# A change to a kernel

A Trainium2 kernel in raw Bass. Each change is traced through the code before it is run; then its result is given, and at the end why.

## The inputs

From the reference program:

~~~python
kernel_name = 'mk_adaln_attn_ffn_d1_seqx_r8_93ae92'
~~~

The reference program's inputs, by name, type and shape:

~~~text
x: float32 [128, 32, 128]
itok_B_0_2: int32 [128]
itok_B_0_63: int32 [128]
L0_cond_W1: float32 [128, 32]
L0_cond_b1: float32 [32]
L0_cond_v: float32 [32]
L0_attn_W_kv_down: float32 [128, 128]
L0_attn_W_k_up: float32 [128, 128]
L0_attn_W_v_up: float32 [128, 128]
L0_attn_W_q: float32 [128, 128]
L0_attn_W_q_rope: float32 [128, 32]
L0_attn_W_k_rope: float32 [128, 32]
L0_attn_W_o: float32 [128, 128]
L0_cond2_W: float32 [64, 128, 128]
L0_cond2_b: float32 [64, 128]
L0_ffn_gate_w: float32 [64, 128]
L0_ffn_gate_bias: float32 [64]
L0_ffn_We_gate: float32 [64, 128, 64]
L0_ffn_We_up: float32 [64, 128, 64]
L0_ffn_We_down: float32 [64, 64, 128]
L0_ffn_Ws_gate: float32 [128, 64]
L0_ffn_Ws_up: float32 [128, 64]
L0_ffn_Ws_down: float32 [64, 128]
~~~

## The kernel

This version passes the check below. Parts that the changes do not touch are left out, as marked.

~~~python
import numpy as np
import concourse.bass as bass
from concourse import mybir
from concourse.alu_op_type import AluOpType as ALU
from contextlib import ExitStack
F32 = mybir.dt.float32
F32R = mybir.dt.float32r
I32 = mybir.dt.int32
ACT = mybir.ActivationFunctionType
AX = mybir.AxisListType.X
P = 128
D = 128
SEQ = 32
NSEQ = 128
HEADS, HD = 16, 8
ROPE = 32
TOK = 512
NBLK = NSEQ * SEQ // TOK
TILES = TOK // P
# ... lines 20 to 22 left out
E, F = 64, 64
GROUPS, PER_GROUP, TOP_GROUPS, TOP_K = 8, 8, 4, 8
ROUTE_SCALE = 2.5
NPAIR = E // 2
UNITS = NPAIR + 1
ATT_SCALE = 1.0 / float(np.sqrt(HD + ROPE))
MASKED = -1.0e30
HG = 4
NG = HEADS // HG
VC = HD + 1
W_COLS, W_TOTAL = {}, 0
# ... lines 34 to 66 left out
def adaln_attention_moe(nc, x_tok, x_feat, prompt, cats, cond_w, cond_b, weights, consts, gate_bias,
                        we_gate, we_up, we_down, ws_gu, ws_down, out):
    ctx = ExitStack()
    with ctx:
        def sb(name, shape, dt=F32):
            return ctx.enter_context(nc.sbuf_tensor(name, shape, dt))
# ... lines 73 to 78 left out
        with ExitStack() as early:
            def sb_early(name, shape):
                return early.enter_context(nc.sbuf_tensor(name, shape, F32))
            wg_raw, wu_raw = sb_early("wg_raw", [P, UNITS, P]), sb_early("wu_raw", [P, NPAIR, P])
            wd_raw = sb_early("wd_raw", [P, UNITS, D])
            x_early = sb_early("x_early", [P, 6, TOK])
            pick = sb_early("pick", [P, 2, 2, P])
            stats = sb_early("stats", [P, 8, NSEQ // SPT])
        wg_lo, wu_lo = sb("wg_lo", [P, UNITS, P], F32R), sb("wu_lo", [P, NPAIR, P], F32R)
        wd_lo = sb("wd_lo", [P, UNITS, D], F32R)
        hid_hi, hid_lo = sb("hid_hi", [P, 3, TOK], F32R), sb("hid_lo", [P, 3, TOK], F32R)
# ... lines 90 to 95 stand in the diff
        gbias = sb("gbias", [P, E])
        cat_row = sb("cat_row", [CATS, NSEQ], I32)
        cat_bias = sb("cat_bias", [P, NSEQ])
        xf = sb("xf", [P, TOK])
        s_t = sb("s_t", [P, NG, TILES * HG * SEQ])
        small = sb("small", [P, 16])
        h_feat = sb("h_feat", [P, TOK])
        q_sb = sb("q_sb", [P, TOK])
        k_blk = sb("k_blk", [P, HG, TOK])
# ... lines 105 to 115 left out
        x2_next = sb("x2_next", [P, TOK])
        c2_tok = att[:, :, :, :].rearrange("p t h d -> p (t h d)")
        c2 = sb("c2", [P, TOK])
        score = sb("score", [P, TILES, E])
        biased = sb("biased", [P, TILES, E])
        rt = sb("rt", [P, 3, TILES * E])
# ... lines 122 to 129 stand in the diff
        act_w = sb("act_w", [P, NH, TOK])
        hid = sb("hid", [P, NH, TOK])
        y = sb("y", [P, TOK])
        xf_in = [x_early[:, i, :] for i in range(4)] + [cwb[:, i, :] for i in range(4)]
        xt_in = [x_early[:, 4, :], x_early[:, 5, :]] + [xf[:, :]] * (NBLK - 2)
        q_first = x_early[:, 0:NG, :]
        wcat_first = wd_raw[:, NPAIR - SPB:NPAIR, :]
        pool_pt = sb("pool_pt", [P, TILES, SPT, SEQ])
        pool_p = sb("pool_p", [P, NBLK * TILES, SEQ])
        tiles32 = "p a (n l) -> p (a n) l"
        sel = act_w[:, 0:2, :].rearrange(tiles32, l=SEQ)
        pool_act = [s_t[:, 0, :], s_t[:, 1, :], rt[:, :, :].rearrange("p a n -> p (a n)")]
        pt_i = best[:, :, :].rearrange("p a n -> p (a n)")[:, 0:NSEQ // SPT].bitcast(I32)
        cat_table = c2[0:CATS, 0:D]
        onehot = c2[0:CATS, D:D + NSEQ]
        cw_dram = nc.dram_tensor("cw_scratch", [E, NSEQ * SEQ], F32).ap()
        banks = ctx.enter_context(nc.psum_tensor("banks", [P, 8, 512], F32))
# ... lines 147 to 152 stand in the diff
                ws_in split_hi split_lo setup fold_ps folded cat_ps cat_read hidden_ps tanh_done score_ps pool_sub pool_exp
# ... lines 154 to 160 stand in the diff
            S[name] = sem(name)
        w_in = [sem(f"w_in{i}") for i in range(3 * (NPAIR // 4))]
        cwb_in = [S[f"cwb_in{i}"] for i in range(4)]
        AHEAD = 5
        STEPS = 33
        EXPS = 10
        LENT = EXPS - AHEAD + 1
# ... lines 168 to 170 left out
        def steps_in(p, b, last=False):
# ... lines 172 to 174 left out
        def pipeline(unit):
            for b in range(NBLK):
                following = b + 1 if b + 1 < NBLK else None
                for p in range(UNITS):
                    unit(b, p, b % 2, following, b == NBLK - 2, b > 0)
        def opening(blk):
            return isinstance(blk, int) and blk == 0
        def gate_bank(p):
            return A0 if p == LENT else U[0] if p == NPAIR else G[p % 2]
        def up_bank(p):
            return A2 if p == LENT else U[p % 2]
        def wait(eng, name, value):
            if not (isinstance(value, int) and value <= 0):
# ... lines 188 to 196 stand in the diff
        ROUTE_HALF = {23: 1, 24: 3, 25: 5, 26: 8, 27: 10, 28: 12, 29: 14}
        WARM_BLANK = 8
        WARM = {12: 1, 13: 1, 14: 1, 15: 1}
        def half_tile(i):
            k, m = divmod(i, 3)
            part = slice(4 * k, 4 * k + 4)
            return tuple(a[:, part, :].rearrange("p a b -> p (a b)")
                         for a in ((wg_hi, wg_lo, wg_raw), (wu_hi, wu_lo, wu_raw), (wd_hi, wd_lo, wd_raw))[m])
        block = ctx.enter_context(nc.Block())
        @block.sync
# ... lines 207 to 217 stand in the diff
            def weight_load(i):
                k, m = divmod(i, 3)
                src = (we_gate, we_up, we_down)[m][:, bass.ts(k, TOK)]
                sp.dma_start(half_tile(i)[2], src).then_inc(w_in[i], 16)
            def token_load(i, name):
                sp.dma_start(xt_in[i].rearrange("p (t d) -> p t d", d=D), x_tok[:, bass.ts(i, TILES), :])\
                    .then_inc(S[name], 16)
            kinds = []
            def attention_loads(p, blk):
                if p == 0:
                    wait(sp, "x2_ready", blk)
                    if blk >= 2:
                        sp.wait_ge(S["pooled_ps"], blk + 1)
                    sp.sem_inc(S["load_turn"], 1)
                    sp.dma_start(xf[:, :], x_feat[:, bass.ds(blk * TOK, TOK)]).then_inc(S["res_in"], 16)
                elif p == 7 and blk >= 2:
                    sp.wait_ge(S["rope_summed"], blk + 1)
                    sp.dma_start(k_rope[:, :], rope_sum[ROPE:2 * ROPE, :]).then_inc(S["krope_in"], 16)
                elif p in range(9, 13):
                    if p == 9:
                        kinds.clear()
                    for s in range(4 * (p - 9), 4 * (p - 9) + 4):
                        kinds.append(sp.value_load(cat_row[0:1, bass.ds(blk * SPB + s, 1)], min_val=0, max_val=CATS - 1))
                elif p in range(13, 17):
                    if p == 13 and not opening(blk):
                        sp.wait_ge(S["score_tile_ps"], blk * TILES + TILES)
                    for s in range(4 * (p - 13), 4 * (p - 13) + 4):
                        sp.dma_start((wcat_first if opening(blk) else wcat)[:, s, :], cond_w[bass.ds(kinds[s] * D, D), :]).then_inc(S["wcat_in"], 16)
                elif p == 21 and 0 < blk < NBLK - 1:
# ... lines 247 to 254 stand in the diff
            attention_loads(0, 0)
            for i in range(6, 14):
                weight_load(i)
            for p in range(AHEAD):
                attention_loads(p, 1)
            def unit_loads(b, p, par, following, last, prev):
                for step, blk in steps_in(p, following, last):
                    attention_loads(step, blk)
                if p < NPAIR and (prev or p >= 2):
                    sp.wait_ge(S["weighted"], b * NPAIR + (NPAIR + p - NCW + 1))
                    if p == (0 if prev else 2):
                        sp.sem_inc(S["load_turn"], 1)
                        sp.wait_ge(S["c2tok_ps"], b + 1)
                        sp.wait_ge(S["cw_stored"], (b + 1) * 32)
                    sp.sem_inc(S["load_turn"], 1)
                    src = cw_dram[2 * p:2 * p + 2, bass.ds(b * TOK, TOK)].unsqueeze(0).to_broadcast([F, 2, TOK])
                    sp.dma_start(cwb[:, p % NCW, :], src).then_inc(cwb_in[p % NCW], 16)
                if not prev and 2 <= p < 12:
                    if p == 2:
                        sp.wait_ge(S["c2tok_ps"], 1)
                    weight_load(p + 12)
                elif not prev and p == 12:
                    sp.dma_start(wg_raw[:, NPAIR, :], ws_gu).then_inc(S["ws_in"], 16)
                    sp.dma_start(wd_raw[0:F, NPAIR, :], ws_down).then_inc(S["ws_in"], 16)
            pipeline(unit_loads)
            sp.wait_ge(S["y_free"], 16 * NBLK + 16)
        @block.scalar
        def _(act):
            def turned_probs(t, blk):
                act.wait_ge(S["probT_ps"], blk * TILES + t + 1)
                if t >= 2:
                    act.wait_ge(S["av_ps"], blk * TILES + t - 1)
                nc.scalar.copy(pt_sb[:, t % 2, :], ((U[0], A1)[t % 2] if opening(blk) else A1)[:, :]).then_inc(S["probT_ready"], 1)
            def key_masks(heads, blk):
                act.wait_ge(S["k_again_ps" if opening(blk) else "k_ps"], 1 if opening(blk) else blk + 1)
                wait(act, "score_tile_ps", blk * TILES)
                for h in heads:
                    nc.scalar.mul(k_blk[:, h, :], (G[1] if opening(blk) else A1)[:, :], C["head_of_group"][:, h:h + 1]).then_inc(S["k_ready"], 1)
            def pooled_out(i):
# ... lines 294 to 298 left out
                nc.scalar.copy(h_feat[:, :], (A0 if i == 0 else G[1] if i == 1 else A1)[:, :]).then_inc(S["pooled_ready"], 1)
            def attention_step(p, blk):
# ... lines 301 to 311 left out
                elif 5 <= p < 9:
# ... lines 313 to 315 left out
                    for r in range(HG):
                        src = A0[32 * s:32 * s + 32, :].rearrange("p (t c r d) -> p t c r d", t=TILES, c=NG, r=HG)
                        dst = v_blk[32 * r:32 * r + 32, :, s, :, r * VC:r * VC + HD]
                        last = nc.scalar.copy(dst, src[:, :, :, r, :])
                    last.then_inc(S["v_ready"], 1)
                elif p == EXPS and opening(blk):
                    for t in range(TILES):
                        act.wait_ge(S["sub_tile"], t + 1)
                        nc.scalar.activation(s_t[:, t, :], s_t[:, t, :], ACT.Exp, scale=ATT_SCALE)\
                            .then_inc(S["prob_tile"], 1)
# ... lines 326 to 328 left out
                elif p == EXPS:
                    for t in range(TILES):
                        act.wait_ge(S["sub_tile"], blk * TILES + t + 1)
                        nc.scalar.activation(s_t[:, t, :], s_t[:, t, :], ACT.Exp, scale=ATT_SCALE)\
                            .then_inc(S["prob_tile"], 1)
# ... lines 334 to 337 left out
                elif p == 17:
                    act.wait_ge(S["attT_ps"], blk + 1)
                    nc.scalar.copy((y if opening(blk) else att_feat)[:, :], A1[:, :]).then_inc(S["attT_ready"], 1)
                elif p == 19:
                    act.wait_ge(S["c2tok_ps"], blk + 1)
                    nc.scalar.copy(c2_tok, A1[:, :]).then_inc(S["c2tok_ready"], 1)
# ... lines 344 to 353 left out
                elif p == CWT:
                    act.wait_ge(S["cwT_ps"], blk + 1)
                    wait(act, "cw_stored", blk * 32)
                    nc.scalar.copy(cw_feat[:, :], (Y if opening(blk) else A0)[:, 0:TOK // 2]).then_inc(S["cwT_ready"], 1)
                elif p == CWT + 1:
                    dst = cw_dram[:, bass.ds(blk * TOK, TOK)].rearrange("e (u two n) -> e u two n", two=2, n=P)
# ... lines 360 to 363 left out
            def round_input(blk, par):
                if not opening(blk):
                    act.wait_ge(S["gate_done"], (blk - 1) * UNITS + 1)
                act.wait_ge(S["c2_ready"], blk + 1)
                nc.scalar.copy(c_hi[par][:, :], c2[:, :]).then_inc(S["c_hi_ready"], 1)
            def split(i):
                if i < NSPLIT:
                    act.wait_ge(w_in[i], 16)
                    hi, lo, raw = half_tile(i)
                    nc.scalar.copy(hi, raw).then_inc(S["split_hi"], 1)
                else:
# ... lines 375 to 380 stand in the diff
            def pool_hidden(g):
                act.wait_ge(S["hidden_ps"], g + 1)
                n = P * (POOLED[g][1] - POOLED[g][0])
                nc.scalar.activation(pool_act[g][:, 0:n], (A0, G[0], U[1])[g][:, 0:n], ACT.Tanh, bias=W["b1"])\
                    .then_inc(S["tanh_done"], 1)
            def pool_exp(g):
# ... lines 387 to 398 stand in the diff
            pool_exp(0)
            act.wait_ge(S["proj_in"], 16)
            act.wait_ge(S["fold_ps"], 1)
            nc.scalar.copy(k_w[:, :], A2[:, 0:D])
            nc.scalar.copy(v_w[:, :], A2[:, D:2 * D])
            for i in range(2):
                nc.scalar.copy(rope_w[:, 2 * ROPE * i:2 * ROPE * i + ROPE], W["qr"][:, bass.ts(i, ROPE)])
                last = nc.scalar.copy(rope_w[:, 2 * ROPE * i + ROPE:2 * ROPE * (i + 1)],
# ... lines 407 to 415 stand in the diff
            for p in range(CWT):
                attention_step(p, 0)
                if p == 8:
# ... lines 419 to 423 left out
                elif p == 17:
                    act.wait_ge(S["cat_ps"], 1)
                    nc.scalar.copy(cat_bias[:, :], Y[:, P:2 * P]).then_inc(S["cat_read"], 1)
# ... lines 427 to 437 left out
            attention_step(1, 1)
            for i in range(8, BEFORE_UNITS):
                split(i)
            def silu(b, p):
                act.wait_ge(S["gate_done"], b * UNITS + p + 1)
                if p < NPAIR:
                    dst = act_w[:, p, :] if b == 0 and p < 2 else gate_bank(p)[:, :]
                    nc.scalar.activation(dst, gate_bank(p)[:, :], ACT.Silu).then_inc(S["silu_done"], 1)
                else:
                    act.wait_ge(S["hid_ready"], b * UNITS + p - NH + 1)
                    nc.scalar.activation(act_w[0:F, p % NH, :], gate_bank(p)[0:F, :], ACT.Silu)\
                        .then_inc(S["silu_done"], 1)
            def rounded(b, p):
                act.wait_ge(S["hid_ready"], b * UNITS + p + 1)
                n = P if p < NPAIR else F
                nc.scalar.copy(hid_hi[0:n, p % NH, :], hid[0:n, p % NH, :]).then_inc(S["hi_ready"], 1)
            def unit(b, p, par, following, last, prev):
                steps = steps_in(p, following, last)
                lent = following is not None and p in (LENT, LENT + 1)
                silu(b, p)
                if p == 1 and not prev:
                    attention_step(CWT, 0)
                    attention_step(CWT + 1, 0)
                if not lent:
                    if p > 0:
                        rounded(b, p - 1)
                    elif prev:
                        rounded(b - 1, UNITS - 1)
                for step, blk in steps:
                    attention_step(step, blk)
                    if step == ROUND:
                        round_input(blk, 1 - par)
                if lent and p == LENT + 1:
                    rounded(b, p - 1)
                if p == Y_STORED and prev:
                    act.wait_ge(S["y_ready"], b + 1)
                    act.dma_start(out[:, bass.ds(b * TOK - TOK, TOK)], y[:, :]).then_inc(S["y_free"], 16)
                if not prev and p in SPLITS:
                    split(SPLITS[p])
                if p == X2_MOVED:
                    act.wait_ge(S["y_free"], b * 16 + 16)
                    nc.scalar.copy(y[:, :], x2_next[:, :]).then_inc(S["x2_moved"], 1)
            pipeline(unit)
            rounded(NBLK - 1, UNITS - 1)
            act.wait_ge(S["y_ready"], NBLK + 1)
            act.dma_start(out[:, bass.ts(NBLK - 1, TOK)], y[:, :]).then_inc(S["y_free"], 16)
        @block.gpsimd
        def _(pool):
            def rope_add(blk):
                pool.wait_ge(S["rot_ready"], blk + 1)
                nc.gpsimd.tensor_add(rope_sum[:, :], rot[:, 0, :], rot[:, 1, :]).then_inc(S["rope_summed"], 1)
            def attention_step(p, blk):
                if 6 <= p < 10:
                    t = p - 6
                    pool.wait_ge(S["biased_tile"], blk * TILES + t + 1)
                    s = s_t[:, t, :].rearrange("p (h k) -> p h k", k=SEQ)
                    nc.gpsimd.tensor_sub(s, s, head_max[:, t, :].unsqueeze(2).to_broadcast([P, TILES * HG, SEQ]))\
                        .then_inc(S["sub_tile"], 1)
# ... lines 496 to 499 left out
            def split(i):
# ... lines 501 to 504 left out
                else:
                    nc.gpsimd.tensor_sub(wg_lo[:, NPAIR, :], wg_raw[:, NPAIR, :], wg_hi[:, NPAIR, :].bitcast(F32))
                    nc.gpsimd.tensor_sub(wd_lo[0:F, NPAIR, :], wd_raw[0:F, NPAIR, :],
                                         wd_hi[0:F, NPAIR, :].bitcast(F32)).then_inc(S["split_lo"], 1)
# ... lines 509 to 516 left out
            pool.wait_ge(S["consts_in"], 16)
# ... lines 518 to 535 left out
            def unit(b, p, par, following, last, prev):
                pool.wait_ge(S["hi_ready"], b * UNITS + p + 1)
                n = P if p < NPAIR else F
                nc.gpsimd.tensor_sub(hid_lo[0:n, p % NH, :], hid[0:n, p % NH, :],
                                     hid_hi[0:n, p % NH, :].bitcast(F32)).then_inc(S["lo_ready"], 1)
                if not prev and p in SPLITS:
                    split(SPLITS[p])
                for step, blk in steps_in(p, following, last):
                    if step == 1:
                        rope_add(blk)
                    attention_step(step, blk)
            pipeline(unit)
        @block.vector
        def _(dve):
            steps = [0]
            def chain(ins, blk):
                steps[0] += 1
                ins.then_inc(S["dve_chain"], 1)
                dve.wait_ge(S["dve_chain"], blk * CHAIN + steps[0])
            def rotate(blk):
                ps = G[0] if blk == 1 else A0
# ... lines 557 to 563 left out
                last.then_inc(S["rot_ready"], 1)
            def after_chain(blk):
                dve.wait_ge(S["dve_chain"], blk * CHAIN + steps[0])
# ... lines 567 to 569 left out
            def attention_step(p, blk):
                if p == 0:
                    steps[0] = 0
                elif 1 <= p < 5:
# ... lines 574 to 578 left out
                    if h < 2 or blk >= 2:
                        nc.vector.tensor_scalar(k_blk[:, h, :], A1[:, :], C["head_of_group"][:, h:h + 1], None, ALU.mult)\
                            .then_inc(S["k_ready"], 1)
# ... lines 582 to 586 left out
                elif 6 <= p < 10:
# ... lines 588 to 590 left out
                    dve.wait_ge(S["score_tile_ps"], blk * TILES + t + 1)
                    if opening(blk):
                        s = s_t[:, t, :].rearrange("p (h k) -> p h k", k=SEQ)
                        ps = first_scores[t].rearrange("p (h k) -> p h k", k=SEQ)
                        bias = rope_mask[:, t, :].unsqueeze(1).to_broadcast([P, HEADS, SEQ])
                    else:
# ... lines 597 to 603 stand in the diff
                    t = p - 13
                    if 0 < blk < NBLK - 1:
                        spread_part(blk + 1, t)
                    ps = (A0, A2)[t % 2][:, 0:HEADS * VC].rearrange("p (h m) -> p h m", m=VC)
                    dve.wait_ge(S["av_ps"], blk * TILES + t + 1)
                    chain(nc.vector.reciprocal(rden[:, t, :], ps[:, :, HD]), blk)
                    nc.vector.tensor_mul(att[:, t, :, :], ps[:, :, 0:HD],
                                         rden[:, t, :].unsqueeze(2).to_broadcast([P, HEADS, HD]))\
                        .then_inc(S["att_ready"], 1)
# ... lines 613 to 715 left out
            def pool_scores(g):
                n = SEQ * TILES * (POOLED[g][1] - POOLED[g][0])
                part = tiles_of(pool_p, g)
                dve.wait_ge(S["score_ps"], g + 1)
                setup(nc.vector.scalar_tensor_tensor(
                    part, tiles_of(sel, g), MASKED, (A1, U[0], U[0])[g][:, 0:n].rearrange("p (n l) -> p n l", l=SEQ),
                    ALU.mult, ALU.add))
                setup(nc.vector.tensor_reduce(tiles_of(largest, g), part, AX, ALU.max))
                nc.vector.tensor_sub(part, part, over_row(largest, g)).then_inc(S["pool_sub"], 1)
# ... lines 725 to 732 left out
            def spread_part(i, s):
# ... lines 734 to 736 left out
                nc.vector.transpose(pool_pt[rows, :, s, :], pool_p[rows, bass.ts(i, TILES), :]).then_inc(S["pool_spread"], 1)
# ... lines 738 to 741 left out
            dve.sem_inc(S["weighted"], NPAIR)
# ... lines 743 to 748 left out
            dve.wait_ge(S["consts_in"], 16)
# ... lines 750 to 755 left out
            pool_scores(0)
            setup(nc.vector.tensor_scalar(count[0], is_kind[0], C["count"][:, 0:1], C["count"][:, 2:3], ALU.mult, ALU.add))
            setup(nc.vector.scalar_tensor_tensor(count[1], is_kind[1], C["count"][:, 1:2], count[0], ALU.mult, ALU.add))
            pool_weights(0)
            dve.wait_ge(S["pt_blank"], 1)
            spread(0)
            dve.wait_ge(S["cats_in"], 48)
# ... lines 763 to 769 stand in the diff
            rotate(0)
# ... lines 771 to 777 stand in the diff
                elif p == 18:
                    pool_scores(2)
                elif p == 20:
                    rotate(1)
                    rest_of_input(0, 0)
                    dve.wait_ge(S["rot_ready"], 2)
                    dve.wait_ge(S["rope_score_ps"], 1)
                    nc.vector.tensor_add(rope_sum[:, :], rot[:, 0, :], rot[:, 1, :]).then_inc(S["rope_summed"], 1)
                    keys_moved(1)
            attention_step(0, 1)
            attention_step(5, 1)
            def total(blk):
                dve.wait_ge(S["down_done"], blk * UNITS + UNITS)
                dve.wait_ge(S["x2_moved"], blk + 1)
                nc.vector.tensor_add(y[:, :], Y[:, :], y[:, :]).then_inc(S["y_ready"], 1)
            def unit(b, p, par, following, last, prev):
# ... lines 794 to 809 stand in the diff
                if p < NPAIR:
                    dve.wait_ge(S["up_done"], b * NPAIR + p + 1)
                    dve.wait_ge(S["weighted"], (b + 1) * NPAIR + p + 1)
# ... lines 813 to 820 stand in the diff
                for step, blk in now:
                    if step == 0:
                        rotate(blk)
# ... lines 824 to 829 stand in the diff
        def _(pe):
            def mm(dst, lhsT, rhs, **k):
                k.setdefault("start", True)
                k.setdefault("stop", True)
                return nc.tensor.matmul(dst, lhsT, rhs, **k)
            def first_products(blk):
                if opening(blk):
                    pe.wait_ge(S["folded"], 1)
                    pe.wait_ge(S["pool_sub"], 1)
# ... lines 839 to 842 left out
                mm(A1[:, :], k_w[:, :], h_feat[:, :]).then_inc(S["k_ps"], 1)
                if opening(blk):
                    mm(G[1][:, :], k_w[:, :], h_feat[:, :]).then_inc(S["k_again_ps"], 1)
            def value_products(blk):
                pe.wait_ge(S["rot_ready"], blk + 1)
# ... lines 848 to 850 left out
            def attention_step(p, blk):
# ... lines 852 to 869 left out
                elif p == 6 and opening(blk):
                    pe.wait_ge(S["rope_mask_ready"], 1)
                    pe.wait_ge(S["k_ready"], HG)
                    pe.wait_ge(S["tanh_done"], 2)
                    for t in range(TILES):
                        for g in range(NG):
                            for r in range(SPT):
                                tok = bass.ts(t * SPT + r, SEQ)
                                last = mm(first_scores[t][32 * r:32 * r + 32, bass.ts(g, P)], q_first[:, g, tok], k_blk[:, :, tok])
                        last.then_inc(S["score_tile_ps"], 1)
                elif p in (6, 8) and not opening(blk):
                    pair = (p - 6, p - 5)
# ... lines 882 to 889 stand in the diff
                            rows = slice(32 * g, 32 * g + 32)
                            last = mm((A2, A1)[g % 2][32 * r:32 * r + 32, bass.ts(t, P)], q_sb[rows, bass.ts(s, SEQ)],
                                      k_blk[rows, :, bass.ts(s, SEQ)], tile_position=(32 * g, 32 * r))
                    last.then_inc(S["score_tile_ps"], 2)
                if 12 <= p < 16:
                    t = p - 12
                    pe.wait_ge(S["prob_tile"], t + 1 if opening(blk) else blk * NG + NG)
                    if opening(blk):
                        pe.wait_ge(S["pool_sub" if t % 2 == 0 else "biased_tile"], 2)
                        if t >= 2:
                            pe.wait_ge(S["probT_ready"], t - 1)
# ... lines 901 to 907 stand in the diff
                    last.then_inc(S["probT_ps"], 1)
                if 13 <= p < 17:
                    t = p - 13
                    pe.wait_ge(S["probT_ready"], blk * TILES + t + 1)
                    if t == 0:
                        if opening(blk):
                            pe.wait_ge(S["v_ready"], TILES)
                        else:
                            pe.wait_ge(S["weighted"], blk * NPAIR + LENT + 1)
                    elif t == 1 and opening(blk):
                        pe.wait_ge(S["biased_tile"], 1)
                    elif t == 1:
                        pe.wait_ge(S["hid_ready"], (blk - 1) * UNITS + LENT + 1)
                    elif t >= 2:
                        pe.wait_ge(S["att_ready"], blk * TILES + t - 1)
# ... lines 923 to 926 left out
                    last.then_inc(S["av_ps"], 1)
                elif p == 17:
                    pe.wait_ge(S["att_ready"], blk * TILES + TILES)
# ... lines 930 to 932 left out
                    last.then_inc(S["attT_ps"], 1)
                elif p == 18:
                    pe.wait_ge(S["attT_ready"], blk + 1)
# ... lines 936 to 965 left out
            def warm(n, dst=U[1]):
                for _ in range(n):
                    mm(dst[:, 0:P], C["ident"], C["ident"])
            def pool_hidden(g):
                first, last = POOLED[g]
                pe.wait_ge(S[f"x_in{g}"], 16 * (last - first))
# ... lines 972 to 976 left out
            def pool_scores(g):
                n = POOLED[g][1] - POOLED[g][0]
                pe.wait_ge(S["tanh_done"], g + 1)
                dst = (A1, U[0], U[0])[g][:, 0:P * n].rearrange("p (i t l) -> p i t l", t=TILES, l=SEQ)
                hidden = pool_act[g][:, 0:P * n].rearrange("p (i n) -> p i n", n=P)
                for t in range(TILES):
                    for s in range(SPT):
                        last = mm(dst[32 * s:32 * s + 32, :, t, :], vrep[:, t, :], hidden[:, :, bass.ts(s, SEQ)])
                last.then_inc(S["score_ps"], 1)
            def pool_out(i):
                pe.wait_ge(S["pool_spread"], SPT * (i + 1))
                if i == 0:
                    pe.wait_ge(S["xt_in0"], 16)
                elif i == 1:
                    pe.wait_ge(S["xt_in1"], 16)
                    pe.wait_ge(S["biased_tile"], TILES)
                else:
                    pe.wait_ge(S["xt_in"], 16 * (i - 1))
                    pe.wait_ge(S["c2tok_ready"], i)
                dst = A0 if i == 0 else G[1] if i == 1 else A1
                for t in range(TILES):
                    last = mm(dst[:, bass.ts(t, P)], xt_in[i][:, bass.ts(t, D)], pool_pt[:, t, :, :].rearrange("p s j -> p (s j)"))
                last.then_inc(S["pooled_ps"], 1)
            pe.wait_ge(S["cond_in"], 16)
            pe.wait_ge(S["consts_in"], 16)
            pool_hidden(0)
            warm(2)
            pe.wait_ge(S["vrep_ready"], 1)
            pool_scores(0)
            pe.wait_ge(S["proj_in"], 16)
            first, width = W_COLS["k"][0], 2 * D + 2 * ROPE
# ... lines 1008 to 1018 stand in the diff
                if p == 6:
                    pool_hidden(2)
                elif p == 16:
                    pool_scores(2)
                elif p == 9:
                    pe.wait_ge(S["onehot_ready"], 1)
                    mm(Y[:, P:2 * P], cat_table, onehot).then_inc(S["cat_ps"], 1)
                elif p == 18:
                    pool_out(1)
                elif p == 19:
                    pe.wait_ge(S["pooled_ready"], 2)
                    mm(G[0][:, :], rope_w[:, :], h_feat[:, :]).then_inc(S["rope_ps"], 1)
                elif p == 21:
                    mm(A1[:, :], k_w[:, :], h_feat[:, :]).then_inc(S["k_ps"], 1)
                    pe.wait_ge(S["tanh_gate"], 1)
                    mm(A2[:, :], W["q"], h_feat[:, :]).then_inc(S["q_ps"], 1)
                if p >= 9:
# ... lines 1036 to 1048 stand in the diff
            def three(dst, w_hi, w_lo, m_hi, m_lo, first, final):
                mm(dst, w_hi, m_hi, start=first, stop=False)
                mm(dst, w_lo, m_hi, start=False, stop=False)
                return mm(dst, w_hi, m_lo, start=False, stop=final)
            def down(b, p):
                n = P if p < NPAIR else F
                pe.wait_ge(S["lo_ready"], b * UNITS + p + 1)
                if b == 0 and p % 4 == 0:
                    pe.wait_ge(S["split_lo"], 3 * (p // 4) + 3 if p < NPAIR else NSPLIT + 1)
                if p == 0:
                    if b == 0:
                        pe.wait_ge(S["weighted"], NPAIR + 1)
# ... lines 1061 to 1072 stand in the diff
                    if following is not None:
# ... lines 1074 to 1104 stand in the diff
            pipeline(unit)
            for p in range(UNITS - NH, UNITS):
                down(NBLK - 1, p)
def kernel(x, itok_B_0_2, itok_B_0_63, L0_cond_W1, L0_cond_b1, L0_cond_v, L0_attn_W_kv_down, L0_attn_W_k_up,
# ... lines 1109 to 1152 left out
~~~

## The check

Each version is built for the chip and then run in the instruction-level simulator with its race detector on. The run must end, and the outputs must be finite and agree with the reference within bounds. A version can fail by a data race, a semaphore race, a deadlock, NaN or inf, wrong values, a read of memory that it has not written, or a refusal by the build. The simulator fills memory that was never written with NaN and refuses most reads of bytes that still belong to an earlier tile.

## Change 1, to the kernel above

~~~diff
--- before.py
+++ after.py
@@ -90,6 +90,7 @@
         c_hi1, c_lo1 = sb("c_hi1", [P, TOK], F32R), sb("c_lo1", [P, TOK], F32R)
         wg_hi, wu_hi = sb("wg_hi", [P, UNITS, P], F32R), sb("wu_hi", [P, NPAIR, P], F32R)
         wd_hi = sb("wd_hi", [P, UNITS, D], F32R)
+        c_hi0, c_lo0 = sb("c_hi0", [P, TOK], F32R), sb("c_lo0", [P, TOK], F32R)
         k_w, v_w = sb("k_w", [P, D]), sb("v_w", [P, D])
         rope_w = sb("rope_w", [P, P])
         vrep = sb("vrep", [P, TILES, SEQ])
@@ -122,8 +123,7 @@
         best = sb("best", [P, TILES, 8])
         cw = sb("cw", [P, TILES, E])
         cw_feat = sb("cw_feat", [2 * E, TOK // 2])
-        c_hi = [sb("c_hi0", [P, TOK], F32R), c_hi1]
-        c_lo = [sb("c_lo0", [P, TOK], F32R), c_lo1]
+        c_hi, c_lo = [c_hi0, c_hi1], [c_lo0, c_lo1]
         NCW = 4
         NH = 3
         cwb = sb("cwb", [P, NCW, TOK])
@@ -147,6 +147,7 @@
         A0, A1, A2, G0, G1, U0, U1, Y = [banks[:, i, :] for i in range(8)]
         G, U = [G0, G1], [U0, U1]
         first_scores = [A2, A1, G0, G1]
+        first_bank = [Y, A1]
         S = {}
         for name in """cond_in consts_in proj_in prompt_in cats_in x_in0 x_in1 x_in2 xt_in0 xt_in1 xt_in blank pt_blank
                 vrep_ready onehot_ready pool_chain pool_spread
@@ -154,7 +155,7 @@
                 pool_prob pooled_ps pooled_ready
                 cwb_ps pick_ready res_in krope_in krope_ready wcat_in cw_stored y_free cwb_in0 cwb_in1 cwb_in2 cwb_in3
                 q_ps rope_ps k_ps k_again_ps q_ready rot_ready rope_summed k_ready v_ps v_ready rope_score_ps rope_mask_ready
-                score_tile_ps biased_tile sub_tile prob_tile probT_ps probT_ready av_ps att_ready attT_ps attT_ready
+                score_tile_ps score_read biased_tile sub_tile prob_tile probT_ps probT_ready av_ps att_ready attT_ps attT_ready
                 wo_ps x2_ready c2tok_ps c2tok_ready c2_ps c2_ready gate_ps tanh_gate score_ready biased_ready cw_ready cwT_ps cwT_ready
                 dve_chain c_hi_ready c_lo_ready x2_moved gate_done silu_done up_done weighted hid_ready hi_ready
                 lo_ready down_done y_ready load_turn""".split():
@@ -188,9 +189,9 @@
                 eng.wait_ge(S[name], value)
         POOLED = [(0, 1), (1, 4), (4, 8)]
         NSPLIT = 24
-        BEFORE_UNITS = 10
-        SPLITS = {4: 10, **{p: p + 5 for p in range(6, 17)}, 26: 22, 27: 23, 28: 24}
-        CHAIN = 25
+        BEFORE_UNITS = 8
+        SPLITS = {1: 8, 4: 9, **{p: p + 4 for p in range(6, 17)}, 25: 21, 26: 22, 27: 23, 28: 24}
+        CHAIN = 21
         CWT = 31
         ROUND, LOW = 22, 30
         ROUTE_FULL = {22: [0], 23: [2], 24: [4], 25: [6, 7], 26: [9], 27: [11], 28: [13], 29: [15]}
@@ -207,11 +208,12 @@
         def _(sp):
             cond = W_COLS["kvT"][0]
             sp.dma_start(w[:, 0:cond], weights[:, 0:cond]).then_inc(S["cond_in"], 16)
-            sp.dma_start(c[:, :], consts).then_inc(S["consts_in"], 16)
+            sp.dma_start(xf_in[0], x_feat[:, bass.ts(0, TOK)]).then_inc(S["x_in0"], 16)
             sp.dma_start(pt_i, prompt).then_inc(S["prompt_in"], 16)
-            sp.dma_start(xf_in[0], x_feat[:, bass.ts(0, TOK)]).then_inc(S["x_in0"], 16)
             sp.dma_start(w[:, cond:], weights[:, cond:]).then_inc(S["proj_in"], 16)
             sp.dma_start(xt_in[0].rearrange("p (t d) -> p t d", d=D), x_tok[:, 0:TILES, :]).then_inc(S["xt_in0"], 16)
+            for i in range(1, 4):
+                sp.dma_start(xf_in[i], x_feat[:, bass.ts(i, TOK)]).then_inc(S["x_in1"], 16)
             sp.dma_start(cat_row[:, :], cats.to_broadcast([CATS, NSEQ])).then_inc(S["cats_in"], 16)
             sp.dma_start(cat_table, cond_b).then_inc(S["cats_in"], 16)
             sp.dma_start(gbias[:, :], gate_bias.to_broadcast([P, E])).then_inc(S["cats_in"], 16)
@@ -247,8 +249,11 @@
                     sp.wait_ge(S["x2_ready"], blk + 1)
                     sp.sem_inc(S["load_turn"], 1)
                     token_load(blk + 1, "xt_in")
-            for i in range(3):
+            for i in range(4, NBLK):
+                sp.dma_start(xf_in[i], x_feat[:, bass.ts(i, TOK)]).then_inc(S["x_in2"], 16)
+            for i in range(6):
                 weight_load(i)
+            token_load(1, "xt_in1")
             sp.wait_ge(S["cats_in"], 48)
             for p in range(9, 17):
                 attention_loads(p, 0)
@@ -375,6 +380,7 @@
                     act.wait_ge(S["ws_in"], 32)
                     nc.scalar.copy(wg_hi[:, NPAIR, :], wg_raw[:, NPAIR, :])
                     nc.scalar.copy(wd_hi[0:F, NPAIR, :], wd_raw[0:F, NPAIR, :]).then_inc(S["split_hi"], 1)
+            act.dma_start(c[:, :], consts).then_inc(S["consts_in"], 16)
             act.sem_inc(S["y_free"], 16)
             act.wait_ge(S["blank"], 1)
             nc.scalar.activation(small[:, :], small[:, :], ACT.Tanh).then_inc(S["blank"], 1)
@@ -387,12 +393,6 @@
                 act.wait_ge(S["pool_sub"], g + 1)
                 part = pool_p[:, TILES * POOLED[g][0]:TILES * POOLED[g][1], :]
                 nc.scalar.activation(part, part, ACT.Exp).then_inc(S["pool_exp"], 1)
-            def weight_load(i):
-                k, m = divmod(i, 3)
-                src = (we_gate, we_up, we_down)[m][:, bass.ts(k, TOK)]
-                act.dma_start(half_tile(i)[2], src).then_inc(w_in[i], 16)
-            for i in range(1, NBLK):
-                act.dma_start(xf_in[i], x_feat[:, bass.ts(i, TOK)]).then_inc(S["x_in1" if i < 4 else "x_in2"], 16)
             act.wait_ge(S["cond_in"], 16)
             act.wait_ge(S["consts_in"], 16)
             pool_hidden(0)
@@ -407,9 +407,6 @@
                                       A2[:, 2 * D + ROPE * i:2 * D + ROPE * (i + 1)])
             last.then_inc(S["folded"], 1)
             pool_hidden(1)
-            for i in range(3, 6):
-                weight_load(i)
-            act.dma_start(xt_in[1].rearrange("p (t d) -> p t d", d=D), x_tok[:, bass.ts(1, TILES), :]).then_inc(S["xt_in1"], 16)
             pooled_out(0)
             split(0)
             split(1)
@@ -597,7 +594,8 @@
                         s = s_t[:, t, :].rearrange("p (t h k) -> p t h k", h=HG, k=SEQ)
                         ps = (A2, A1)[t % 2][:, :].rearrange("p (t h k) -> p t h k", h=HG, k=SEQ)
                         bias = rope_mask[:, :, :].unsqueeze(2).to_broadcast([P, TILES, HG, SEQ])
-                    chain(nc.vector.tensor_add(s, ps, bias), blk)
+                    nc.vector.tensor_add(s, ps, bias).then_inc(S["score_read"], 1)
+                    dve.wait_ge(S["score_read"], blk * TILES + t + 1)
                     nc.vector.tensor_reduce(head_max[:, t, :], s_t[:, t, :].rearrange("p (n k) -> p n k", k=SEQ), AX, ALU.max)\
                         .then_inc(S["biased_tile"], 1)
                 elif 13 <= p < 17:
@@ -763,7 +761,6 @@
             setup(nc.vector.tensor_copy(onehot, cat_row[:, :]))
             nc.vector.tensor_scalar(onehot, onehot, C["index"][0:CATS], None, ALU.is_equal).then_inc(S["onehot_ready"], 1)
             setup(select(1, NBLK))
-            pool_scores(1)
             def rest_of_input(blk, par):
                 dve.wait_ge(S["c_hi_ready"], blk + 1)
                 nc.vector.tensor_sub(c_lo[par][:, :], c2[:, :], c_hi[par][:, :].bitcast(F32)).then_inc(S["c_lo_ready"], 1)
@@ -771,7 +768,9 @@
             for p in range(UNITS):
                 attention_half_step(p, 0)
                 attention_step(p, 0)
-                if p == 9:
+                if p == 5:
+                    pool_scores(1)
+                elif p == 9:
                     pool_weights(1)
                 elif p == 16:
                     spread(1)
@@ -794,16 +793,12 @@
                 now = steps_in(p, following, last)
                 if p == NH - 1 and prev:
                     total(b - 1)
+                first = b == 0 and p < 2
                 dve.wait_ge(S["silu_done"], b * UNITS + p + 1)
-                if p < NPAIR:
-                    if b == 0 and p < 2:
-                        dve.wait_ge(S["cwb_ps"], p + 1)
-                        gate, weight = act_w[:, p, :], G[p]
-                    else:
-                        loaded = b * NPAIR // NCW + p // NCW + 1 - (1 if p % NCW < 2 else 0)
-                        dve.wait_ge(cwb_in[p % NCW], 16 * loaded)
-                        gate, weight = gate_bank(p)[:, :], cwb[:, p % NCW, :]
-                    nc.vector.tensor_mul(act_w[:, p % NH, :], gate, weight)\
+                if p < NPAIR and not first:
+                    loaded = b * NPAIR // NCW + p // NCW + 1 - (1 if p % NCW < 2 else 0)
+                    dve.wait_ge(cwb_in[p % NCW], 16 * loaded)
+                    nc.vector.tensor_mul(act_w[:, p % NH, :], gate_bank(p)[:, :], cwb[:, p % NCW, :])\
                         .then_inc(S["weighted"], 1)
                 for step, blk in now:
                     attention_half_step(step, blk)
@@ -813,8 +808,11 @@
                 else:
                     dve.wait_ge(S["down_done"], b * UNITS + p - NH + 1)
                 n, up = (P, up_bank(p)[:, :]) if p < NPAIR else (F, gate_bank(p)[F:2 * F, :])
+                if first:
+                    dve.wait_ge(S["cwb_ps"], p + 1)
+                    up = first_bank[p]
                 nc.vector.tensor_mul(hid[0:n, p % NH, :], act_w[0:n, p % NH, :], up).then_inc(S["hid_ready"], 1)
-                if not prev and p == 6:
+                if not prev and p == 5:
                     pool_weights(2)
                 if not prev and p == 0:
                     now = []
@@ -824,6 +822,10 @@
                     attention_step(step, blk)
                     if step == LOW:
                         rest_of_input(blk, 1 - par)
+            for p in range(2):
+                dve.wait_ge(S["silu_done"], p + 1)
+                dve.wait_ge(S["up_done"], p + 1)
+                nc.vector.tensor_mul(act_w[:, p, :], act_w[:, p, :], U[p]).then_inc(S["weighted"], 1)
             pipeline(unit)
             total(NBLK - 1)
         @block.tensor
@@ -882,8 +884,10 @@
                     if p == 6:
                         pe.wait_ge(S["rope_mask_ready"], blk + 1)
                         pe.wait_ge(S["k_ready"], blk * HG + HG)
+                        if blk == 1:
+                            pe.wait_ge(S["hid_ready"], 2)
                     else:
-                        pe.wait_ge(S["biased_tile"], blk * NG + 2)
+                        pe.wait_ge(S["score_read"], blk * NG + 2)
                     for s in range(SPB):
                         t, r = divmod(s, SPT)
                         for g in pair:
@@ -901,7 +905,7 @@
                     elif t > 0:
                         pe.wait_ge(S["probT_ready"], blk * TILES + t)
                     else:
-                        pe.wait_ge(S["biased_tile"], blk * TILES + TILES)
+                        pe.wait_ge(S["score_read"], blk * TILES + TILES)
                     for g in range(NG):
                         probs = s_t[:, t, bass.ts(g, P)] if opening(blk) else s_t[:, g, bass.ts(t, P)]
                         last = nc.tensor.transpose(((U[0], A1)[t % 2] if opening(blk) else A1)[:, bass.ts(g, P)], probs, C["ident"])
@@ -1008,11 +1012,9 @@
             mm(A2[:, 0:width], W["kvT"], w[:, first:first + width]).then_inc(S["fold_ps"], 1)
             pool_hidden(1)
             warm(2)
+            pool_out(0)
             pool_scores(1)
-            warm(6)
-            pool_out(0)
             pe.wait_ge(S["setup"], 2)
-            warm(2)
             first_products(0)
             for p in range(CWT):
                 attention_step(p, 0)
@@ -1036,13 +1038,13 @@
                     warm(WARM.get(p, 0), Y)
             def first_weights():
                 pe.wait_ge(S["cat_read"], 1)
-                warm(9, Y)
+                warm(7, Y)
                 attention_step(CWT, 0)
                 pe.wait_ge(S["cwT_ready"], 1)
-                pe.wait_ge(S["silu_done"], 2)
+                pe.wait_ge(S["k_ready"], 2 * HG)
                 pe.wait_ge(S["pick_ready"], 1)
                 for u in range(2):
-                    dst = G[u].rearrange("p (u two n) -> p two u n", two=2, n=P)
+                    dst = first_bank[u].rearrange("p (u two n) -> p two u n", two=2, n=P)
                     for i in range(2):
                         last = mm(dst[:, i], pick[:, u, i, :], cw_feat[:, :])
                     last.then_inc(S["cwb_ps"], 1)
@@ -1061,12 +1063,7 @@
                     pe.wait_ge(S["y_ready"], b + 1)
                 three(Y[:, :], wd_hi[0:n, p, :], wd_lo[0:n, p, :], hid_hi[0:n, p % NH, :], hid_lo[0:n, p % NH, :],
                       p == 0, p == UNITS - 1).then_inc(S["down_done"], 1)
-            def unit(b, p, par, following, last, prev):
-                if p == 0:
-                    pe.wait_ge(S["c_lo_ready"], b + 1)
-                    if not prev:
-                        pe.wait_ge(S["rot_ready"], 2)
-                        pe.wait_ge(S["pool_sub"], 3)
+            def gate(b, p, par, following):
                 if b == 0 and p % 4 == 0:
                     pe.wait_ge(S["split_lo"], 3 * (p // 4) + 2 if p < NPAIR else NSPLIT + 1)
                 if p == LENT:
@@ -1074,31 +1071,50 @@
                         pe.wait_ge(S["v_ready"], following * TILES + TILES)
                 elif p == NPAIR:
                     pe.wait_ge(S["hid_ready"], b * UNITS + (p - 1))
+                elif b == 0 and p in (2, 3):
+                    pe.wait_ge(S["silu_done"], p - 1)
                 else:
                     pe.wait_ge(S["weighted"], (b + 1) * NPAIR + (p - 3 if p == LENT + 2 else p - 1))
                 three(gate_bank(p)[:, :], wg_hi[:, p, :], wg_lo[:, p, :], c_hi[par][:, :], c_lo[par][:, :], True, True)\
                     .then_inc(S["gate_done"], 1)
+            def up(b, p, par, following, prev):
+                if p == LENT:
+                    if following is not None:
+                        pe.wait_ge(S["score_read"], following * TILES + TILES - 1)
+                elif b == 0 and p in (2, 3):
+                    pe.wait_ge(S["weighted"], NPAIR + p - 1)
+                elif p >= 2:
+                    pe.wait_ge(S["hid_ready"], b * UNITS + (p - 3 if p == LENT + 2 else p - 1))
+                elif p == 0 and prev:
+                    pe.wait_ge(S["hid_ready"], b * UNITS)
+                three(up_bank(p)[:, :], wu_hi[:, p, :], wu_lo[:, p, :], c_hi[par][:, :], c_lo[par][:, :], True, True)\
+                    .then_inc(S["up_done"], 1)
+            def unit(b, p, par, following, last, prev):
+                if p == 0:
+                    pe.wait_ge(S["c_lo_ready"], b + 1)
+                    if not prev:
+                        pe.wait_ge(S["rot_ready"], 2)
+                        pe.wait_ge(S["pool_sub"], 3)
+                ahead = not prev and p in (2, 3)
+                if not ahead:
+                    gate(b, p, par, following)
                 if p >= NH:
                     down(b, p - NH)
                 elif prev:
                     down(b - 1, UNITS + p - NH)
-                if p < NPAIR:
-                    if p == LENT:
-                        if following is not None:
-                            pe.wait_ge(S["biased_tile"], following * TILES + TILES)
-                    elif p >= 2:
-                        pe.wait_ge(S["hid_ready"], b * UNITS + (p - 3 if p == LENT + 2 else p - 1))
-                    elif p == 0 and prev:
-                        pe.wait_ge(S["hid_ready"], b * UNITS)
-                    three(up_bank(p)[:, :], wu_hi[:, p, :], wu_lo[:, p, :], c_hi[par][:, :], c_lo[par][:, :], True, True)\
-                        .then_inc(S["up_done"], 1)
+                if p < NPAIR and not ahead:
+                    up(b, p, par, following, prev)
                 steps = steps_in(p, following, last)
                 if not prev and p == 0:
                     value_products(1)
                     steps = []
                 elif not prev and p == 1:
                     attention_step(5, 1)
+                    for q in (2, 3):
+                        gate(b, q, par, following)
                     first_weights()
+                    for q in (2, 3):
+                        up(b, q, par, following, prev)
                 for step, blk in steps:
                     attention_step(step, blk)
             pe.sem_inc(S["y_ready"], 1)
~~~

### Trace

1. Hunks in order.
 - `c_hi0, c_lo0` are allocated earlier, with the same shapes.
 - `first_bank = [Y, A1]` and semaphore `score_read` are new.
 - `BEFORE_UNITS` goes 10→8, `SPLITS` is remapped, `CHAIN` goes 25→21.
 - SP takes over the x_feat, weight and xt_in1 loads; ACT takes consts.
 - The scores add increments `score_read` instead of `dve_chain`.
 - `pool_scores(1)` moves to p==5 and `pool_weights(2)` to p==5.
 - For units 0 and 1 of block 0, DVE first multiplies `act_w` by `U[p]`, then by `first_bank[p]`.
 - PE waits move from `biased_tile` to `score_read`; step 6 of block 1 gains `hid_ready` 2.
 - `pool_out(0)` moves before `pool_scores(1)`, and warm calls are dropped.
 - `first_weights` targets Y and A1. `gate`/`up` are split out, and units 2 and 3 are issued ahead.

2. Allocation. The early tensors total 16896+16384+16896+12288+2048+1024 = 65536 bytes and are overlaid. `wg_lo`, `wu_lo`, `wd_lo` cover the raw weights, `hid_hi`/`hid_lo` cover `x_early`, `c_hi1` covers `pick`, and `c_lo1` covers `stats` plus 1024 bytes. All of these still come before the moved pair. The moved pair starts after `wd_hi`, past the overlay, and the sum is unchanged. Closed.

3. Loads. `xf_in[1..3]` give `x_in1` 48 and `pool_hidden(1)` waits `16 * (last - first)` = 48. `xf_in[4..7]` give `x_in2` 64, the value for g=2. Each is a full count, as the Trainium skill requires in its DMA page. `token_load(1, "xt_in1")` has the old destination and source, and `pool_out(1)` waits 16. Weights 0..5, then 6..13, are each loaded once on their own `w_in[i]`; the down weights among them reach unit 15, below `wcat_first` at 16. Consts are issued by ACT before any wait, and the printed streams wait `consts_in` 16.

4. Splits. Steps before the units cover 0..7, since `range(8, 8)` is now empty. The map gives 1:8, 4:9, 6..16:10..20, 25:21, 26:22, 27:23, 28:24, so nothing is missing. Deadlines:
 - gate 8 needs 8, already done; down(8), in unit 11, needs 9, from p=1.
 - gate 12 needs 11, from p=6; gate 24 needs 20, i=19 at p=15.
 - down(24), in unit 27, needs 21, i=20 at p=16.
 - gate 28 needs 23, i=22 at p=26; down(28), in unit 31, needs 24, i=23 at p=27.
 - gate 32 needs 25, i=24 at p=28.
 Every source precedes its consumer.

5. Chain count. Four adds per block leave the chain, and 25−4 = 21. The reduce after each add is covered by `dve.wait_ge(S["score_read"], blk * TILES + t + 1)`, so the same-engine read-after-write that the Trainium skill warns of in its Vector engine page is still fenced.

6. Does the earlier `score_read` release a bank too early? At step 8, PE waits blk*4+2: tiles 0 and 1 have left A2 and A1. Step 12 waits for all four adds before writing A1, and reads `s_t` only after `prob_tile`. `up` at LENT=6 writes A2 after blk*4+3; A2 holds tiles 0 and 2 by `(A2, A1)[t % 2]`, and tile 3 is in A1. The reduce reads only SBUF. Closed.

7. Setup order on PE. `pool_out(0)` writes A0; tanh of g=0 has finished with it, because `pool_scores(0)` waited `tanh_done` 1. It needs `pool_spread` 4 from `spread(0)`, which DVE reaches without score group 1. ACT's `pool_hidden(1)` needs `hidden_ps` 2, issued before. No cycle.

8. `pool_scores(1)` at DVE p==5. It reads U[0]. PE next writes U[0] in the opening transpose t=0, which waits `pool_sub` 2. `pool_act[1]` is `s_t[:, 1, :]`, overwritten at DVE step 7, after DVE has seen `score_ps` 2. Could ACT wait for `pool_sub` 2 before DVE p=5? Its visible code before the loop has no `pool_exp(1)`, and the loop's extra actions start at p==8. The steps' bodies and some `setup` users are left out. `pool_weights(2)` needs the third exp, whose place is left out.

9. Block 0, PE unit 0: gate into G0 waits `c_lo_ready`, `rot_ready` 2, `pool_sub` 3, `split_lo` 2; then up into U0, `value_products(1)`. Unit 1: gate G1, up U1, `attention_step(5, 1)`, none printed as needing the new DVE products. ACT `silu(0,0)` and `silu(0,1)` give `silu_done` 1 and 2. DVE's pre-loop waits `silu_done` p+1 and `up_done` p+1, multiplies, and brings `weighted` from 32 to 33 and 34. DVE's `attention_step(5, 1)` stands before that pre-loop, and PE's step 5 comes after up 1 without awaiting `weighted`. No cycle.

10. Units 2 and 3 ahead. Gate 2 overwrites G0 after `silu_done` 1; gate 3 overwrites G1 after `silu_done` 2. Those are the only readers now, since the cwb product has left G. Up 2 and up 3 wait `weighted` NPAIR+1 = 33 and 34, which are the reads of U0 and U1. Gate 4 waits 35 and gate 5 waits 36, the weighting of units 2 and 3. Up 4 waits `hid_ready` 3. Closed.

11. `first_weights`. `cat_read` protects Y[:, P:2P], then the cwT transpose goes into Y. ACT copies it after `silu(0,1)`, before `rounded(0, 0)`, so `cwT_ready` does not depend on hid. The picks then fill Y. For A1, `k_ready` 8 says all four head masks of block 1 have read it. Are they produced before ACT blocks on hid? ACT runs step 1 before the units and step 5 in unit 0, DVE runs `keys_moved(1)` at p==20; step bodies are partly left out, but ACT has no further step of block 1 before `rounded(0, 0)`, and the passing version also needed 8 at step 6 under the same blocking. The bank of PE step 5 is in omitted lines; step 6 waits `rope_mask_ready` for a bank in {A2, A1} and `k_ready` for the A1 keys, which fits A2.

12. Readers of the picks. `hid(0,0)` waits `cwb_ps` 1 and `weighted` 33; `hid(0,1)` waits 2 and 34. Each has one PSUM input and one SBUF input, which is legal. Can down(0,0) overwrite Y early? It waits `lo_ready` 1, which follows `hi_ready` 1, which follows `hid_ready` 1. Can step 6 overwrite A1 early? `pe.wait_ge(S["hid_ready"], 2)` forbids it. DVE runs `attention_step(6, 1)` after `hid(0,1)`, so that wait can be met. The half step placed before it is left out; its tables are the routing ones, 23 to 29.

13. Values. The product is silu·up·weight, reordered only. Unit 2 takes cwb slot 2 with count 16, unit 4 takes slot 0 with count 1+1−1 = 1, as loaded. Later blocks keep the gate, down, up order: gate(1,0) waits 63, up(1,0) waits `hid_ready` 33.

14. Weighing. No fault follows from the printed lines. The riskiest new access is the pick product in A1, closed on entry by `k_ready` 2*HG and on exit by `hid_ready` 2. The remaining risk lies in omitted step bodies and setup waits. The forecast is a pass.

Verdict before the run: it passes the check (chance of passing: 85 in 100).

### Result

The version failed with a data race.

~~~text
RaceCondition: Single-core race (core 0)
WRITE(hid) without proper synchronization with prior op READ(hid) which is Pool instruction #30, but this WRITE is only synchronized with Pool instructions through #28.
Prior Instruction I-4686 :  PL TensorTensor wait:S[hi_ready]>=1 out=[dt.float32r@hid_lo_set:[[1536, 128], [1, 512]]] in=[dt.float32@hid_set:[[1536, 128], [1, 512]], dt.float32@hid_hi_set:[[1536, 128], [1, 512]]] op=AluOpType.subtract  update:S[lo_ready]++1
Current Instruction I-5557 : DVE TensorTensor wait:S[weighted]>=36 out=[dt.float32@hid_set:[[1536, 128], [1, 512]]] in=[dt.float32@act_w_set:[[1536, 128], [1, 512]], dt.float32@banks_set+3072:[[4096, 128], [1, 512]]] op=AluOpType.mult  update:S[hid_ready]++1
~~~

## Trying a fix

The current instruction is the DVE multiply of unit 3 of block 0: its `weighted>=36` is NPAIR + 3 + 1, and it writes `hid` slot 3 % NH = 0. The prior one is the Pool subtraction for unit 0 (`hi_ready>=1`), which reads that slot. The multiply also waits `up_done` 4. Before the change PE issued up 3 after `down(0, 0)`, which waits `lo_ready` 1, so that count implied Pool's read. The call `up(b, q, par, following, prev)` for `q in (2, 3)` now issues up 3 in unit 1, before that down product, and the implication is gone. The repair needs the multiply to await `down_done` 1, which covers Pool's read and PE's use of the rounded slots. Waiting at the reuse keeps the products ahead. Unit 2 takes an unused slot, and units 4 onward still issue up after down.

~~~diff
--- before.py
+++ after.py
@@ -812,4 +812,6 @@
                     dve.wait_ge(S["cwb_ps"], p + 1)
                     up = first_bank[p]
+                elif b == 0 and p == NH:
+                    dve.wait_ge(S["down_done"], 1)
                 nc.vector.tensor_mul(hid[0:n, p % NH, :], act_w[0:n, p % NH, :], up).then_inc(S["hid_ready"], 1)
                 if not prev and p == 5:
~~~

`down_done` 1 follows `lo_ready` 1, hence Pool's read of slot 0, and ACT's rounding of unit 3 follows through `hid_ready`. The new risk is a deadlock, but PE reaches `down(0, 0)` at the start of unit 3, needing only DVE work from earlier units; the old order asked the same through `up_done` 4. No count or space changes. A second fault in left-out step bodies, hidden so far by this early stop, is the main doubt. Chance of passing: 85 in 100.

The patched version passed the check.

The run confirms that the race is gone and no deadlock follows, though not on a chip, where it was not run. The patch cures it with more order than needed: "The repair needs the multiply to await `down_done` 1" is too strong, since the multiply overwrites `hid`, PE reads `hid_hi` and `hid_lo`, and by the printed lines `lo_ready` 1 would do, though that version was not run. It gives up overlap of unit 3's product with `down(0, 0)`. No other printed place needs mending.

## Why change 1 failed

Overwriting a ring slot needs the completion of every reader of its old contents. The message applies that rule, and the Trainium skill's architecture page calls unsynchronised access by independent engines a real hazard. Before the change only PE's queue order carried Pool's completion to DVE, through a count that names neither Pool nor the slot. On a chip `hid_lo` could take unit 3's values; how often is not run.

The trace in hindsight. Step 10 went wrong. It closed units 2 and 3 ahead on the PSUM banks alone: "Up 2 and up 3 wait `weighted` NPAIR+1 = 33 and 34 ... Closed." It assumed that moving a matmul matters only for the bank it writes, and never asked what its semaphore had carried. Step 12 quoted `lo_ready` 1 as the guard of `down(0,0)`, and step 13 noted gate, down, up for later blocks only. Neither asked what block 0 lost. Step 14's "No fault follows from the printed lines" is therefore false as well: `hid[0:n, p % NH, :]` with `NH = 3` reuses slot 0 at unit 3, Pool reads that slot, and DVE's printed waits there no longer reach Pool's read.

The sister slot in `hid_hi` stays ordered even without the patch: ACT reaches `rounded(0, 3)` after `silu(0, 4)`, whose `gate_done` 5 follows `down(0, 0)` on PE. The sums of steps 2, 4 and 13 recount correctly.

To carry over. When a matmul is issued earlier than another on the same queue, list every wait on its completion semaphore and check which waits of the overtaken instructions it used to carry, above all where a consumer then overwrites a ring slot another engine reads.
